# A change to a kernel

A Trainium2 kernel in raw Bass. Each change is traced through the code before it is run; then its result is given, and at the end why.

## The inputs

From the reference program:

~~~python
kernel_name = 'mk_flamingo_gated_d1_seqx_r4_57fc34'
~~~

The reference program's inputs, by name, type and shape:

~~~text
x: float32 [4, 512, 256]
ctx_2048: float32 [4, 512, 512]
mask_BxS2_ik0: int32 [4, 512]
g_xattn: float32 [1]
g_ffn: float32 [1]
L0_xattn_b: float32 [1]
L0_ffn_w_gate: int32 [768, 256]
L0_ffn_w_up: int32 [768, 256]
L0_ffn_w_down: int32 [256, 768]
~~~

## The kernel

This version passes the check below. Parts that the changes do not touch are left out, as marked.

~~~python
from contextlib import ExitStack
import concourse.bass as bass
from concourse import mybir
F32 = mybir.dt.float32
F16 = mybir.dt.float16
BF16 = mybir.dt.bfloat16
I32 = mybir.dt.int32
ALU = mybir.AluOpType
ACT = mybir.ActivationFunctionType
AX = mybir.AxisListType
P = 128
NH, DH = 8, 32
HG = P // DH
NG = NH // HG
NPART = 3
Q_BY_DMA = 2
N_BY_DMA = (0, 1, 2, 3, 4, 5, 6)
LN_EPS = 1e-5
MASK_STEP = -1e30
W_SCALE = 1.0 / 127.0
W_LIMIT = 2047.0
H_SHRINK = 1.0 / 8.0
SQUARES = 512
WARM_UP = (4, 3, 3, 3, 3, 3, 3, 3)
FIRST_WARM_UP = 14
K_LIMIT = 1300.0
SHUT_OUT = -42496.0
WIDE = "wide_"
FILL_FROM = 1
ON_ACT = ((1, 1), (2, 0), (2, 1), (3, 0), (3, 1))
class Plan:
    def __init__(self, steps, n_early, early_banks, banks, emptied_by):
        self.emptied_by = emptied_by
        self.nth, self.of_kind, self.fill, self.who, self.rank = {}, {}, {}, [], []
        self.banks, self.before, last = [], [], {}
        for place, step in enumerate(steps):
# ... lines 37 to 41 left out
            if engine is not None:
# ... lines 43 to 49 left out
                self.rank.append(self.who.count(engine))
    def bank(self, step):
        return self.banks[self.fill[step]]
    def filled(self, step):
        return self.fill[step] + 1
    def emptied(self, step):
        n = self.fill[step]
        return self.emptied_by[self.who[n]], self.rank[n]
    def last_user(self, step):
        n = self.before[self.fill[step]]
        return None if n is None else (self.emptied_by[self.who[n]], self.rank[n])
    def early_users(self, bank):
        mine = [n for n, b in enumerate(self.banks) if b == bank]
        return [(self.emptied_by[who], max(self.rank[n] for n in mine if self.who[n] == who))
                for who in self.emptied_by if any(self.who[n] == who for n in mine)]
def emptied_by_engine(kind, step):
    if kind in ("mask_t", "k_stack", "flag_sum", "row_max", "attn_t", "k_block", "fill_t"):
        return "act" if kind == "k_stack" and step[1:] in ON_ACT else "dve"
    if kind in ("mask_rows", "max_t", "q_wide", "n_t", "weigh"):
        return "act"
    if kind == "q_stack":
        return "dve" if step[1:] == (1, 1) else "act"
    if kind == "w_wide":
        return "act" if step[1] % 2 else "dve"
    return None
STATS_PAIRS = {(1, 2): (2, 3), (1, 4): (4, 5), (1, 6): (6, 7)}
def stats_of(which, r):
    first = r - r % 2
    return first if which == 1 and r in STATS_PAIRS.get((1, first), ()) else r
def halves_of(step):
    kind, which, r = step
    return (r,) if kind.startswith(WIDE) else STATS_PAIRS.get((which, r), (r,))
def norm1_on_pool(step):
    return step[0] == "norm1" and step[1] in (2, 3, 4, 5, 6, 7)
CODES = {"br": "bias_row", "mc": "mask_cast", "mt": "mask_t", "eb": "exp_bias", "fr": "fill_row", "ft": "fill_t",
         "wu": "warm_up", "wc": "w_cast", "wn": "w_turn", "sq": "squares", "ck": "check", "fs": "flag_sum",
         "ys": "y_scale", "sa": "stats1", "sb": "stats2", "na": "norm1", "nb": "norm2", "ha": "high1", "hb": "high2",
         "la": "low1", "lb": "low2", "du": "dup", "kp": "k_parts", "kr": "k_rest", "ks": "k_stack", "qs": "q_stack",
         "qn": "q_turn", "rm": "row_max", "mx": "max_t", "sc": "scores", "ws": "weigh",
         "at": "attn_t", "nt": "n_t", "nn": "n_turn", "hi": "hidden", "pr": "product",
         "hs": "h_split", "do": "down", "fi": "finish", "jp": "jump"}
ORDER = {
    "sp": """
        qn2 wn1 qn3 wn0 nn0 wn2 qn4 nn1 qn5 nn2 nn3 qn6 fi0 qn7 nn4 nn5 fi1 nn6 fi2 fi3 fi4 fi5 fi6 fi7""",
    "pe": """
        ks0 mt qs0.0 wu5 wu0 qs0.1 rm0.0 rm0.1 wu7 rm0.2 qs1.0 rm0.3 mx0 rm1.0 qs1.1 rm1.1 wu3 sc0.0 sc0.1 rm1.2 sc0.2
        ft sc0.3 rm1.3 wu6 ws0 ks1.0 mx1 wu2 at0.0 ks1.1 at0.1 sc1.0 rm2.0 rm2.1 wu4 rm2.2 sc1.1 rm2.3 sc1.2 sc1.3
        rm3.0 rm3.1 mx2 ws1 rm3.2 sc2.0 rm3.3 sc2.1 at1.0 sc2.2 at1.1 mx3 sc2.3 wu1 sc3.0 sc3.1 hi0.0 ws2 hi0.1 hi0.2
        at2.0 at2.1 sc3.2 hi0.3 ks2.0 hi0.4 rm4.0 ks2.1 hi0.5 do0.0 do0.1 sc3.3 rm4.1 do0.2 rm4.2 hi1.0 hi1.1 do0.3
        rm4.3 hi1.2 ws3 hi1.3 mx4 hi1.4 at3.0 sc4.0 hi1.5 rm5.0 at3.1 sc4.1 do0.4 do0.5 ks3.0 sc4.2 hi2.0 sc4.3 rm5.1
        hi2.1 ws4 hi2.2 rm5.2 hi2.3 at4.0 ks3.1 do1.0 hi2.4 rm5.3 at4.1 do1.1 do1.2 mx5 do1.3 hi2.5 rm6.0 hi3.0 do1.4
        rm6.1 sc5.0 do1.5 hi3.1 sc5.1 hi3.2 sc5.2 rm7.0 hi3.3 sc5.3 rm6.2 hi3.4 ws5 rm6.3 do2.0 do2.1 at5.0 mx6 hi3.5
        at5.1 do2.2 sc6.0 hi4.0 rm7.1 sc6.1 rm7.2 sc6.2 hi4.1 sc6.3 rm7.3 hi4.2 ws6 mx7 do2.3 hi4.3 do2.4 sc7.0 hi4.4
        do2.5 sc7.1 at6.0 at6.1 do3.0 hi4.5 sc7.2 sc7.3 hi5.0 do3.1 hi5.1 do3.2 ws7 hi5.2 hi5.3 at7.0 at7.1 do3.3
        do3.4 do3.5 hi5.4 hi5.5 do4.0 fs do4.1 do4.2 hi6.0 do4.3 hi6.1 do4.4 do4.5 hi6.2 hi6.3 do5.0 do5.1 hi6.4 nt7
        hi6.5 do5.2 hi7.0 do5.3 hi7.1 do5.4 do5.5 hi7.2 hi7.3 do6.0 do6.1 hi7.4 do6.2 do6.3 hi7.5 do6.4 do6.5 do7.0
        do7.1 do7.2 do7.3 do7.4 do7.5""",
    "dve": """
        sa0 kp0 br na0 mc kr0 sa1 du0 ks0 mt na1 sa2 rm0.0 du1 eb rm0.1 rm0.2 rm0.3 fr rm1.0 kp1 du2 sa4 rm1.1 rm1.2
        ft rm1.3 sa6 ks1.0 du3 at0.0 at0.1 rm2.0 rm2.1 rm2.2 sb0 rm2.3 rm3.0 kp2 kp3 rm3.1 du4 rm3.2 rm3.3 at1.0 at1.1
        sb1 pr0.0 pr0.1 at2.0 pr0.2 at2.1 pr0.3 rm4.0 sb2 pr0.4 pr0.5 rm4.1 ys du5 pr1.0 rm4.2 pr1.1 pr1.2 rm4.3 pr1.3
        du6 at3.0 pr1.4 rm5.0 at3.1 du7 pr1.5 sb3 rm5.1 pr2.0 pr2.1 fi0 rm5.2 pr2.2 at4.0 pr2.3 rm5.3 pr2.4 at4.1
        rm6.0 pr2.5 sb4 pr3.0 pr3.1 rm6.1 pr3.2 rm7.0 rm6.2 fi1 pr3.3 rm6.3 at5.0 pr3.4 at5.1 pr3.5 pr4.0 rm7.1 rm7.2
        sb5 rm7.3 pr4.1 ck pr4.2 pr4.3 fi2 pr4.4 at6.0 pr4.5 at6.1 sb6 pr5.0 pr5.1 pr5.2 at7.0 at7.1 pr5.3 fi3 pr5.4
        sb7 pr5.5 pr6.0 fs pr6.1 fi4 pr6.2 pr6.3 pr6.4 pr6.5 pr7.0 pr7.1 fi5 pr7.2 pr7.3 pr7.4 pr7.5 fi6 jp fi7""",
    "act": """
        ha0 qs0.0 eb ha1 qs0.1 wc0 qs1.0 ha2 wc1 mx0 qs1.1 sc0.0 sc0.1 ha3 sc0.2 sc0.3 wc2 ws0 ha4 mx1 ks1.1 sc1.0 sq0
        sc1.1 sc1.2 sc1.3 hb0 mx2 ws1 sc2.0 sc2.1 sc2.2 mx3 sc2.3 sq1 ha5 sc3.0 sq2 hi0.0 sc3.1 ws2 hi0.1 ha6 hb1
        hi0.2 hs0.0 hs0.1 hi0.3 ks2.0 sc3.2 hi0.4 hs0.2 hs0.3 ks2.1 hi0.5 sc3.3 sq3 hi1.0 hs0.4 hs0.5 ha7 sq4 hi1.1
        hi1.2 hs1.0 hb2 ws3 hi1.3 hs1.1 mx4 hi1.4 sc4.0 hi1.5 hs1.2 sc4.1 hs1.3 ks3.0 hs1.4 sc4.2 sc4.3 hi2.0 hi2.1
        hb3 ws4 hi2.2 hi2.3 hs1.5 hs2.0 hs2.1 ks3.1 hi2.4 hs2.2 sq5 hs2.3 mx5 hi2.5 sq6 sq7 hi3.0 hs2.4 sc5.0 hi3.1
        hs2.5 sc5.1 hi3.2 hs3.0 hs3.1 sc5.2 sc5.3 hi3.3 hs3.2 hb4 hi3.4 ws5 sq8 hs3.3 mx6 hi3.5 sq9 sc6.0 hs3.4 hi4.0
        sc6.1 hs3.5 sc6.2 hi4.1 sc6.3 hi4.2 ws6 hs4.0 mx7 hb5 hi4.3 hs4.1 hs4.2 sc7.0 sc7.1 hi4.4 hs4.3 hi4.5 sc7.2
        sc7.3 hi5.0 hs4.4 hs4.5 hi5.1 ws7 hi5.2 hb6 hs5.0 hs5.1 hi5.3 hs5.2 hs5.3 hi5.4 hi5.5 hs5.4 hi6.0 hs5.5 hi6.1
# ... lines 124 to 151 left out
def narrow_orders(NC):
    orders = {engine: [step_of(code, NC - 1) for code in codes.split()] for engine, codes in ORDER.items()}
    steps = []
    for engine in ("pe", "dve", "act", "pool", "sp"):
        known = set(steps)
        steps += [step for step in orders[engine] if step not in known and step[0] != "norm1"]
    steps += sorted(step for engine in ("dve", "pool") for step in orders[engine] if step[0] == "norm1")
    return orders, steps, steps.index(("hidden", 0, 0))
def wide_steps(B, MT, NC):
    R = 2 * B
# ... lines 162 to 181 left out
def flamingo_block_kernel(nc, x, ctx, mask, g_xattn, g_ffn, attn_b, w_gate, w_up, w_down, out):
    B, S, D = x.shape
    SK = ctx.shape[1]
    HID = w_gate.shape[0]
    QT, NC, MT, KD = S // P, SK // P, HID // P, D // P
    LAST = NC - 1
    NT, R, SH = B * QT, 2 * B, S // 2
    assert (NH * DH, ctx.shape[2], D, QT, NC) == (D, 2 * D, 256, 4, 4)
    Q_SCALE = DH ** -0.5
    stack = ExitStack()
    with stack:
        def sb(name, shape, dt):
            return stack.enter_context(nc.sbuf_tensor(name, shape, dt))
        def sem(name):
            return stack.enter_context(nc.semaphore(name))
# ... lines 197 to 199 left out
        NLB = 4
# ... lines 201 to 206 left out
        NPB = 8
# ... lines 208 to 214 left out
        NHB = 4
# ... lines 216 to 224 left out
        sum_cols = sb("sum_cols", [P, NG, DH], F32)
        head_rows = sb("head_rows", [P, NH], BF16)
        max_sel = sb("max_sel", [P, NH, P], BF16)
        ones_b = sb("ones_b", [P, P], BF16)
        neg_half = sb("neg_half", [P, 4], F32)
        gates = sb("gates", [P, 3], F32)
        tanh_g = sb("tanh_g", [P, 2], F32)
        y_scale = sb("y_scale", [P, 1], F32)
        stats = sb("stats", [P, 2 * R, 2, 6], F32)
        mv = sb("mv", [P, 2 * R, 2, 3], F32)
        var_eps = sb("var_eps", [P, 2 * R, 2], F32)
        rstd = sb("rstd", [P, 2 * R, 2], F32)
        neg_mean = sb("neg_mean", [P, 2 * R, 2], F32)
# ... lines 238 to 244 left out
        NSUMS = 3 * MT * D // SQUARES + 1
        square_sums = sb("square_sums", [P, NSUMS], F32)
        dump = kv_rest[:, 1:LAST, :].rearrange("p c d -> p (c d)").rearrange("p (b d) -> p b d", b=B)
        NZERO = B * NC + NSUMS
# ... lines 249 to 259 left out
        NF = B - FILL_FROM
# ... lines 261 to 272 left out
        q_wide = q_mem[:, NC * NH * P:NC * NH * P + NG * S].rearrange("p (g s) -> p g s", g=NG)
# ... lines 274 to 280 left out
        ps = stack.enter_context(nc.psum_tensor("ps", [P, 8, 512], F32))
        WORK, SCORES, O_BANK, HID_BANKS, Y_BANK = (0, 1), (2, 3), 4, (5, 6), 7
        def bank32(n):
            return ps[:, n, :]
        def y_tile(r, t):
            return bank32(SCORES[t])[:, 0:D] if r == R - 1 else bank32(Y_BANK)[:, t * D:(t + 1) * D]
        def bank16(n):
            return ps[:, n, :].bitcast(F16)
        def bankb(n):
            return ps[:, n, :].bitcast(BF16)
        WIDE_SUMS = bank32(HID_BANKS[0])[:, 0:SH]
        x_loaded = [sem(f"x_loaded{r}") for r in range(R)]
        kv_loaded = [sem(f"kv_loaded{b}") for b in range(B)]
        kv_rest_loaded = sem("kv_rest_loaded")
        mask_row_loaded, bias_row_ready = sem("mask_row_loaded"), sem("bias_row_ready")
        fill_row_ready = sem("fill_row_ready")
        mask_loaded, gates_loaded = sem("mask_loaded"), sem("gates_loaded")
        w_loaded = [sem(f"w_loaded{i}") for i in range(3)]
        pool_done = sem("pool_done")
        CONSTS = 14 + NPART
        selector_ready = sem("selector_ready")
        zeros_written = sem("zeros_written")
        tanh_ready = sem("tanh_ready")
        dve_done = sem("dve_done")
        mask_cast, bias_split = sem("mask_cast"), sem("bias_split")
        key_bias_ready, exp_bias_ready = sem("key_bias_ready"), sem("exp_bias_ready")
# ... lines 307 to 313 left out
        w_cast, w_wide_cast = sem("w_cast"), sem("w_wide_cast")
        work_filled = sem("work_filled")
        emptied_by = {"dve": sem("work_emptied_dve"), "act": sem("work_emptied_act")}
# ... lines 317 to 331 left out
        plan = Plan(steps + wide, n_early, WORK + HID_BANKS, WORK, emptied_by)
# ... lines 333 to 335 left out
        def ln_slot(kind, which, r):
            pre = WIDE if kind.startswith(WIDE) else ""
            return norm_place[f"{pre}norm{which}", r] % NLB
        def norm_before(kind, which, r):
            pre = WIDE if kind.startswith(WIDE) else ""
            place = norm_place[f"{pre}norm{which}", r]
            return None if place < NLB else norms[place - NLB]
        def small(which, r):
            return (which - 1) * R + r
        def wait_normed(eng, stats_step):
            kind, which, r = stats_step
            step = (kind.replace("stats", f"norm{which}"), r)
            if step in plan.nth:
                eng.wait_ge(normed1 if which == 1 else normed2, plan.nth[step] + 1)
        def wait_norm_used(eng, kind, which, r):
# ... lines 351 to 358 left out
            elif w == 1:
                if (WIDE + "q_wide", p // 2, NG - 1) in plan.nth:
                    eng.wait_ge(work_filled, plan.filled((WIDE + "q_wide", p // 2, NG - 1)))
            else:
                eng.wait_ge(work_filled, plan.filled((WIDE + "n_t", p)))
        def norm_parts(step):
            kind, which, r = step
            slot = ln_slot(kind, which, r)
            if which == 2:
                n = r % 2
                return norm32[:, slot, :, :], norm16[:, n, :, 0, :], norm16[:, n, :, 1, :]
            full = norm32[:, slot, :, :].rearrange("p t (h d) -> p (t h) d", h=NH)
            return full, q_parts[:, r % NLB, :, 0, 0, :], q_parts[:, r % NLB, :, 0, 1, :]
        def key_parts(b):
            full = kv[:, b, 0:D].rearrange("p (h d) -> p h d", h=NH).unsqueeze(2).to_broadcast((P, NH, 2, DH))
            return full, k_parts[:, b % 2, :, 0, :, :], k_parts[:, b % 2, :, 1, :, :]
        def mask_blocks(step, table):
            return table.rearrange("p (b c) k -> p b c k", c=NC)[:, step[1], :, :]
        def chunk_kv(b, c):
            return kv[:, b, :] if c == LAST else kv_rest[:, c, :]
        def q_stack_out(step):
            _, b, qt = step
            return (q_stacks[:, b, qt, :, :],
                    bank16(plan.bank(step)).rearrange("p (h k) -> p h k", h=NH))
        def k_half_out(step):
            _, b, g = step
            return (k_stacks[:, b, g * HG:(g + 1) * HG, :],
                    bank32(plan.bank(step)).rearrange("p (h k) -> p h k", h=HG))
        def wide_weights_out(step):
            wh, part = divmod(step[1], 2)
            w, half = divmod(wh, 2)
            M2 = MT // 2
            got = bank32(plan.bank(step))[:, 0:M2 * P].rearrange("p (m k) -> p m k", m=M2)
            if w < 2:
                return (w_gu_t32[:, w, half, part * M2 * P:(part + 1) * M2 * P]
                        .rearrange("p (m k) -> p m k", m=M2), got)
            return w_d_t32[:, part * M2:(part + 1) * M2, half * P:(half + 1) * P], got
        block = stack.enter_context(nc.Block())
        def load_x(eng, r):
            eng.dma_start(x_sb[:, 2 * r:2 * r + 2, :],
                          x[r // 2, (r % 2) * SH:(r % 2 + 1) * SH, :].rearrange("(t p) d -> p t d", p=P)
                          ).then_inc(x_loaded[r], 16)
        def load_kv(eng, b):
            eng.dma_start(kv[:, b, :], ctx[b, LAST * P:SK, :]).then_inc(kv_loaded[b], 16)
        @block.sync
        def _(sp):
            load_x(sp, 0)
            load_kv(sp, 0)
            load_x(sp, 1)
            load_x(sp, 2)
            load_kv(sp, 1)
            load_x(sp, 3)
            for n, g in enumerate((g_xattn, g_ffn, attn_b)):
                sp.dma_start(gates[:, n:n + 1], g.partition_broadcast(P)).then_inc(gates_loaded, 16)
            for i, w in ((0, w_gate), (1, w_up)):
                sp.dma_start(w_raw[:, i, :].rearrange("p (m d) -> p m d", d=D),
                             w.rearrange("(m p) d -> p m d", p=P)).then_inc(w_loaded[i], 16)
            load_x(sp, 4)
            load_kv(sp, 2)
            load_x(sp, 5)
# ... lines 419 to 423 left out
            def store_last(t):
                sp.wait_ge(last_finished, t + 1)
                row = (R - 1) % 2 * SH + t * P
                sp.dma_start(out[(R - 1) // 2, row:row + P, :], x_sb[:, 2 * (R - 1) + t, :]).then_inc(last_stored, 16)
            def store_rows(r, done):
                sp.dma_start(out[r // 2, (r % 2) * SH:(r % 2 + 1) * SH, :].rearrange("(t p) d -> p t d", p=P),
                             x_sb[:, 2 * r:2 * r + 2, :]).then_inc(done, 16)
            def run(steps):
                for step in steps:
                    kind = step[0].removeprefix(WIDE)
                    if kind == "w_turn":
                        i = step[1]
                        sp.wait_ge(w_cast, i + 1)
                        out_t = w_gu_t[:, i, :, :, :] if i < 2 else w_d_t[:, :, :, :]
                        sp.dma_start_transpose(out_t.rearrange("p a b k -> p (a b) k"), w16[:, i, :]
                                               ).then_inc(w_turned[i], 16)
                    elif kind == "n_turn":
                        r = step[1]
                        sp.wait_ge(norm_high, plan.nth["high", 2, r] + 1)
                        sp.wait_ge(norm_low, plan.nth["low", 2, r] + 1)
                        if r >= 2:
                            sp.wait_ge(hid_filled, (r - 1) * MT)
                        sp.dma_start_transpose(
                            n_t16[:, r % 2, :, :, :].rearrange("p t k s -> p (t k) s"),
                            norm16[:, r % 2, :, :, :].rearrange("p t l d -> p (t l d)")).then_inc(n_turned[r], 16)
                    elif kind == "q_turn":
                        r = step[1]
                        sp.wait_ge(q_doubled, r + 1)
                        for t in range(2):
                            qt = 2 * (r % 2) + t
                            sp.dma_start_transpose(
                                q_stacks[:, r // 2, qt, :, :],
                                q_parts[:, r % NLB, t * NH:(t + 1) * NH, :, :, :].rearrange("p h a l d -> p (h a l d)")
                            ).then_inc(q_turned[2 * r + t], 16)
                    elif kind == "load":
                        b = step[1]
                        for r in (2 * b, 2 * b + 1):
                            load_x(sp, r)
                        if b >= 1:
                            used = plan.nth[WIDE + "weigh_d", b - 1, 1, NG - 1, NC - 1]
                            sp.wait_ge(weighed, used + 1)
                        sp.dma_start(kv_rest[:, :, :], ctx[b, 0:LAST * P, :].rearrange("(c p) d -> p c d", p=P)
                                     ).then_inc(kv_rest_loaded, 16)
                    elif kind == "finish":
                        r = step[1]
                        sp.wait_ge(y_read, plan.nth[step] + 1)
                        store_rows(r, stored)
# ... lines 471 to 486 left out
        def _(pool):
            pool.memset(ones_b[:, :], 1.0).then_inc(pool_done, 1)
            for m in (bias_row[:, :, :], fill_row[:, :], ident32[:, :], ident16[:, :], identb[:, :], sum_cols[:, :, :]):
                pool.memset(m, 0.0).then_inc(pool_done, 1)
            pool.memset(neg_half[:, :], -0.5).then_inc(pool_done, 1)
            pool.memset(ones32[:, :], 1.0).then_inc(pool_done, 1)
            pool.memset(head_rows[:, :], 0.0).then_inc(pool_done, 1)
            pool.wait_ge(pool_done, 10)
            for m in (ident32, ident16, identb):
                pool.affine_select(out=m[:, :], in_=m[:, :], compare_op=ALU.not_equal, fill=1.0, base=0,
                                   pattern=[[-1, P]], channel_multiplier=1).then_inc(pool_done, 1)
            pool.affine_select(out=sum_cols[:, :, :], in_=sum_cols[:, :, :], compare_op=ALU.not_equal, fill=1.0,
                               base=0, pattern=[[-1, NG], [1, DH]], channel_multiplier=0).then_inc(pool_done, 1)
            for part in range(NPART):
                if part:
                    pool.wait_ge(pool_done, 14 + part)
                pool.affine_select(out=head_rows[:, :], in_=head_rows[:, :], compare_op=ALU.not_equal, fill=1.0,
                                   base=-NH * part, pattern=[[-1, NH]], channel_multiplier=1).then_inc(pool_done, 1)
            def run(steps):
                for step in steps:
                    kind = step[0].removeprefix(WIDE)
                    if kind == "stats":
                        halves = halves_of(step)
                        at = slice(small(step[1], halves[0]), small(step[1], halves[-1]) + 1)
                        pool.wait_ge(var_ready, plan.nth[step] + 1)
                        pool.tensor_tensor(rstd[:, at, :], var_eps[:, at, :],
                                           neg_half[:, 0:2 * len(halves)].rearrange("p (h t) -> p h t", t=2),
                                           ALU.pow).then_inc(rstd_ready, 1)
                    elif kind == "norm1" and norm1_on_pool(step):
                        r = step[1]
                        slot = ln_slot(step[0], 1, r)
                        pool.wait_ge(rstd_ready, plan.nth["stats", 1, stats_of(1, r)] + 1)
                        wait_norm_used(pool, step[0], 1, r)
                        pool.wait_ge(normed1, plan.nth[step])
                        for i in range(2):
                            ins = pool.tensor_scalar(norm32[:, slot, i, :], x_sb[:, 2 * r + i, :],
                                                     neg_mean[:, small(1, r), i:i + 1], rstd[:, small(1, r), i:i + 1],
                                                     ALU.add, ALU.mult)
                        ins.then_inc(normed1, 1)
                    elif kind == "norm2":
                        r = step[1]
                        slot = ln_slot(step[0], 2, r)
                        pre = step[0].replace("norm2", "stats")
                        pool.wait_ge(rstd_ready, plan.nth[pre, 2, r] + 1)
                        wait_norm_used(pool, step[0], 2, r)
                        for i in range(2):
                            ins = pool.tensor_scalar(norm32[:, slot, i, :], x_sb[:, 2 * r + i, :],
                                                     neg_mean[:, small(2, r), i:i + 1], rstd[:, small(2, r), i:i + 1],
                                                     ALU.add, ALU.mult)
                        ins.then_inc(normed2, 1)
                    elif kind == "low":
                        pool.wait_ge(norm_high, plan.nth["high", step[1], step[2]] + 1)
                        full, high, low = norm_parts(step)
                        pool.tensor_tensor(low, full, high, ALU.subtract).then_inc(norm_low, 1)
                    elif kind == "k_parts" and step[1]:
                        b = step[1]
                        pool.wait_ge(k_high, b + 1)
                        full, high, low = key_parts(b)
                        pool.tensor_tensor(low, full, high, ALU.subtract).then_inc(k_low, 1)
                    elif kind == "attn_t":
                        n = plan.nth[step]
                        t = step[1] * QT + step[2]
                        pool.wait_ge(*plan.emptied(step))
                        pool.tensor_tensor(x_sb[:, t, :], x_sb[:, t, :], attn[:, n % 2, :],
                                           ALU.add).then_inc(x1_ready, 1)
                    elif kind == "h_split":
                        _, r, m = step
                        n = r * MT + m
                        pool.wait_ge(h_high, n + 1)
                        pool.tensor_tensor(h16[:, r % 2, m, 1, :], h32[:, n % NHB, :], h16[:, r % 2, m, 0, :],
                                           ALU.subtract).then_inc(h_low, 1)
# ... lines 558 to 564 left out
                pool.wait_ge(y_read, R)
                run(wide)
        @block.scalar
        def _(act):
            act.dma_start(mask_row[:, :], mask[:, LAST * P:SK]).then_inc(mask_row_loaded, 16)
            act.dma_start(mask_raw[:, :], mask.rearrange("b (c k) -> (b c) k", k=P)).then_inc(mask_loaded, 16)
            act.wait_ge(pool_done, CONSTS)
            act.activation(max_sel16[:, :, :], head_rows[:, :].unsqueeze(2).to_broadcast((P, NH, P)), ACT.Copy
                           ).then_inc(selector_ready, 1)
            def run(steps):
                for step in steps:
                    kind, is_wide = step[0].removeprefix(WIDE), step[0].startswith(WIDE)
                    if kind == "high":
# ... lines 578 to 580 left out
                        if old >= 0:
# ... lines 582 to 586 left out
                            else:
                                act.wait_ge(work_filled, plan.filled(
                                    ("q_stack", old // 2, 2 * (old % 2) + 1) if which == 1 else ("n_t", old)))
                        full, high, _ = norm_parts(step)
                        act.activation(high, full, ACT.Copy).then_inc(norm_high, 1)
                        if step == ("high", 1, 1):
                            act.wait_ge(gates_loaded, 48)
                            act.activation(tanh_g[:, :], gates[:, 0:2], ACT.Tanh).then_inc(tanh_ready, 1)
                    elif kind == "exp_bias":
                        act.wait_ge(gates_loaded, 48)
                        act.wait_ge(shut_out_ready, 1)
                        act.activation(exp_bias[:, :], exp_bias[:, :], ACT.Identity, scale=MASK_STEP, bias=gates[:, 2:3]
                                       ).then_inc(shut_out_added, 1)
                        act.wait_ge(shut_out_added, 1)
                        act.activation(exp_bias[:, :], exp_bias[:, :], ACT.Relu, scale=-1.0, bias=gates[:, 2:3]
                                       ).then_inc(shut_out_added, 1)
                    elif kind == "mask_parts":
                        act.activation(max_sel[:, :, :], head_rows[:, :].unsqueeze(2).to_broadcast((P, NH, P)),
                                       ACT.Copy).then_inc(selector_ready, 1)
                    elif kind == "mask_rows":
                        act.wait_ge(zeros_written, 3)
                        act.wait_ge(work_filled, plan.filled(step))
                        act.activation(mask_blocks(step, bias_rows)[0:NPART, :, :],
                                       bankb(plan.bank(step))[0:NPART, 0:4 * P].rearrange("p (c k) -> p c k", k=P),
                                       ACT.Copy).then_inc(emptied_by["act"], 1)
                    elif kind == "q_stack" and emptied_by_engine(kind, step) == "act":
                        act.wait_ge(work_filled, plan.filled(step))
                        act.activation(*q_stack_out(step), ACT.Copy).then_inc(emptied_by["act"], 1)
                    elif kind == "k_stack" and emptied_by_engine(kind, step) == "act":
                        act.wait_ge(work_filled, plan.filled(step))
                        act.activation(*k_half_out(step), ACT.Copy).then_inc(emptied_by["act"], 1)
                    elif kind == "w_wide" and emptied_by_engine(kind, step) == "act":
                        act.wait_ge(work_filled, plan.filled(step))
                        dst, src = wide_weights_out(step)
                        act.activation(dst, src, ACT.Copy).then_inc(emptied_by["act"], 1)
                    elif kind == "w_cast":
                        i = step[1]
                        act.wait_ge(w_loaded[i], 16)
                        act.activation(w16[:, i, :], w_raw[:, i, :], ACT.Copy).then_inc(w_cast, 1)
                    elif kind == "squares":
                        i, n = step[1], plan.nth[step]
# ... lines 628 to 641 left out
                    elif kind == "q_wide":
                        act.wait_ge(work_filled, plan.filled(step))
                        act.activation(q_wide[:, step[2], :], bank32(plan.bank(step)),
                                       ACT.Copy).then_inc(emptied_by["act"], 1)
                    elif kind == "max_t":
                        n = plan.nth[step]
                        act.wait_ge(work_filled, plan.filled(step))
                        if is_wide:
                            act.activation(max_rows[:, n % 2, :], bankb(plan.bank(step))[:, 0:SH],
                                           ACT.Copy).then_inc(emptied_by["act"], 1)
                        else:
                            act.activation(max_rows16[:, n % 2, :], bank16(plan.bank(step))[:, 0:SH],
                                           ACT.Copy).then_inc(emptied_by["act"], 1)
                    elif kind == "scores":
                        b, c, j = step[1], step[4], plan.nth[step]
# ... lines 657 to 726 left out
        def _(dve):
            count = [0]
            def mine(ins):
                ins.then_inc(dve_done, 1)
                count[0] += 1
            def wait_mine():
                dve.wait_ge(dve_done, count[0])
            def mask_steps(step):
                dve.wait_ge(work_filled, plan.filled(step))
                dve.tensor_copy(mask_k[:, :], bank32(plan.bank(step))[:, 0:B * NC]).then_inc(emptied_by["dve"], 1)
                dve.wait_ge(*plan.emptied(step))
                dve.tensor_scalar(exp_bias[:, :], last_mask, -1.0, 1.0, ALU.mult, ALU.add).then_inc(shut_out_ready, 1)
                mine(dve.tensor_scalar(checks[:, 0:B * NC], mask_k[:, :], 0.0, None, ALU.not_equal))
                mine(dve.tensor_scalar(checks[:, NZERO:NZERO + B], last_mask, 1.0, None, ALU.is_ge))
            def exp_bias_steps():
                dve.wait_ge(shut_out_added, 2)
                dve.tensor_scalar(exp_bias[:, :], exp_bias[:, :], -1.0, None, ALU.mult).then_inc(exp_bias_ready, 1)
# ... lines 744 to 759 left out
            def finish_rows(r, place):
                dve.wait_ge(down_done, MT * (place + 1))
                rows = x_sb[:, 2 * r:2 * r + 2, :]
                dve.scalar_tensor_tensor(out=rows, in0=bank32(Y_BANK).rearrange("p (t d) -> p t d", t=2),
                                         scalar=y_scale[:, 0:1], in1=rows, op0=ALU.mult, op1=ALU.add
                                         ).then_inc(y_read, 1)
            def finish_last(t, done):
                if t == 0:
                    dve.wait_ge(first_rows_done, 1)
                else:
                    dve.wait_ge(down_done, MT * R)
                rows = x_sb[:, 2 * (R - 1) + t, :]
                return dve.scalar_tensor_tensor(out=rows, in0=y_tile(R - 1, t), scalar=y_scale[:, 0:1], in1=rows,
                                                op0=ALU.mult, op1=ALU.add).then_inc(done, 1)
            def run(steps):
                for step in steps:
# ... lines 776 to 815 left out
                        r = step[1]
                        dve.wait_ge(norm_low, plan.nth["low", 1, r] + 1)
                        src, dst = (q_parts[:, r % NLB, :, a, :, :].rearrange("p h l d -> p h (l d)")
                                    for a in range(2))
                        dve.tensor_copy(dst, src).then_inc(q_doubled, 1)
                    elif kind == "bias_row":
                        dve.wait_ge(pool_done, 10)
                        dve.wait_ge(mask_row_loaded, 16)
                        dve.tensor_scalar(bias_row[0:1, :, :], mask_row[0:1, :].unsqueeze(1), -SHUT_OUT, SHUT_OUT, ALU.mult, ALU.add
                                          ).then_inc(bias_row_ready, 1)
                    elif kind == "fill_row":
                        dve.wait_ge(pool_done, 10)
                        dve.wait_ge(mask_row_loaded, 16)
                        mine(dve.tensor_reduce(neg_count[:, :], mask_row[:, :], AX.X, ALU.add, negate=True))
                        wait_mine()
                        mine(dve.reciprocal(share[:, :], neg_count[:, :]))
                        wait_mine()
                        dve.tensor_scalar(fill_row[0:B, :], mask_row[:, :], 1.0, share[:, 0:1], ALU.subtract, ALU.mult
                                          ).then_inc(fill_row_ready, 1)
                    elif kind == "fill_t":
                        dve.wait_ge(work_filled, plan.filled(step))
                        dve.tensor_tensor(fillers[:, :, :],
                                          bank32(plan.bank(step))[:, 0:NF * P].rearrange("p (b k) -> p b k", b=NF),
                                          last_mask[:, FILL_FROM:B].unsqueeze(2).to_broadcast((P, NF, P)),
                                          ALU.mult).then_inc(emptied_by["dve"], 1)
                    elif kind == "mask_cast":
                        dve.wait_ge(mask_loaded, 16)
# ... lines 843 to 854 left out
                    elif kind == "k_parts":
# ... lines 856 to 858 left out
                        if b >= 2:
                            dve.wait_ge(work_filled, plan.filled(("k_stack", b - 2) if b - 2 < FILL_FROM else ("k_stack", b - 2, 1)))
                        dve.tensor_scalar(high, full, K_LIMIT, -K_LIMIT, ALU.min, ALU.max).then_inc(k_high, 1)
                    elif kind == "check":
# ... lines 863 to 873 left out
                    elif kind == "flag_sum":
                        dve.wait_ge(work_filled, plan.filled(step))
                        counts = bank32(plan.bank(step))
                        mine(dve.tensor_reduce(verdict[:, 0:1], counts[0:1, 0:NZERO], AX.X, ALU.add))
                        dve.tensor_reduce(verdict[:, 1:2], counts[0:1, NZERO:NZERO + B], AX.X, ALU.min
                                          ).then_inc(emptied_by["dve"], 1)
                        wait_mine()
                        dve.wait_ge(*plan.emptied(step))
                        mine(dve.scalar_tensor_tensor(out=verdict[:, 2:3], in0=verdict[:, 1:2], scalar=1.0,
                                                      in1=verdict[:, 0:1], op0=ALU.is_lt, op1=ALU.add))
# ... lines 884 to 886 left out
                    elif kind == "q_stack" and emptied_by_engine(kind, step) == "dve":
                        dve.wait_ge(work_filled, plan.filled(step))
                        dve.tensor_copy(*q_stack_out(step)).then_inc(emptied_by["dve"], 1)
                    elif kind == "k_stack" and emptied_by_engine(kind, step) == "dve":
                        dve.wait_ge(work_filled, plan.filled(step))
                        if len(step) == 2:
                            dve.tensor_copy(k_stacks[:, step[1], :, :],
# ... lines 894 to 1015 left out
        def _(pe):
            pe.wait_ge(pool_done, 1)
            for _ in range(FIRST_WARM_UP):
                pe.matmul(bank32(Y_BANK), ones_b[:, :], ones_b[:, :].unsqueeze(1).to_broadcast((P, HG, P)),
                          start=True, stop=True)
            pe.wait_ge(pool_done, CONSTS)
            def open_work(step):
                last = plan.last_user(step)
                if last is not None:
                    pe.wait_ge(*last)
                return plan.bank(step)
            def run(steps):
                for step in steps:
# ... lines 1029 to 1033 left out
                        pe.transpose(bank32(n)[:, 0:B * NC], mask_f[:, :], ident32[0:B * NC, 0:B * NC]
                                     ).then_inc(work_filled, 1)
                    elif kind == "warm_up":
                        for _ in range(WARM_UP[step[1]]):
                            pe.matmul(bank32(Y_BANK), ones_b[:, :], ones_b[:, :].unsqueeze(1).to_broadcast((P, HG, P)),
                                      start=True, stop=True)
                    elif kind == "flag_sum":
                        n = open_work(step)
                        pe.wait_ge(checks_made, 1)
                        pe.matmul(bank32(n)[0:1, 0:NZERO + B], ones32[:, 0:1], checks[:, :], start=True, stop=True
                                  ).then_inc(work_filled, 1)
                    elif kind == "mask_rows":
                        n = open_work(step)
# ... lines 1047 to 1060 left out
                    elif kind == "k_stack":
# ... lines 1062 to 1069 left out
                        else:
                            pe.wait_ge(*plan.emptied(("fill_t",)))
                            for j in range(HG):
                                src = k_parts[:, b % 2, step[2] * HG + j, :, :, :].rearrange("p l a d -> p (l a d)")
# ... lines 1074 to 1335 left out
_INS = ['x', 'ctx_2048', 'mask_BxS2_ik0', 'g_xattn', 'g_ffn', 'L0_xattn_b', 'L0_ffn_w_gate', 'L0_ffn_w_up',
        'L0_ffn_w_down']
_OUTS = [((4, 512, 256), 'float32')]
def kernel(**inputs):
# ... lines 1340 to 1345 left out
    for name in _INS:
        a = _np.ascontiguousarray(inputs[name])
        arrays[f"in_{name}_dram"] = a
        args.append(nc.dram_tensor(f"in_{name}_dram", a.shape, _mybir.dt.from_np(a.dtype), kind="ExternalInput").ap())
    for i, (shape, dtype) in enumerate(_OUTS):
        dt = _mybir.dt.from_np(_np.dtype(dtype))
        args.append(nc.dram_tensor(f"out_{i}_dram", shape, dt, kind="ExternalOutput").ap())
# ... lines 1353 to 1357 left out
~~~

## The check

Each version is built for the chip and then run in the instruction-level simulator with its race detector on. The run must end, and the outputs must be finite and agree with the reference within bounds. A version can fail by a data race, a semaphore race, a deadlock, NaN or inf, wrong values, a read of memory that it has not written, or a refusal by the build. The simulator fills memory that was never written with NaN and refuses most reads of bytes that still belong to an earlier tile.

## Change 1, to the kernel above

~~~diff
--- before.py
+++ after.py
@@ -65,7 +65,7 @@
 def emptied_by_engine(kind, step):
     if kind in ("mask_t", "k_stack", "flag_sum", "row_max", "attn_t", "k_block", "fill_t"):
         return "act" if kind == "k_stack" and step[1:] in ON_ACT else "dve"
-    if kind in ("mask_rows", "max_t", "q_wide", "n_t", "weigh"):
+    if kind in ("mask_rows", "gates", "max_t", "q_wide", "n_t", "weigh"):
         return "act"
     if kind == "q_stack":
         return "dve" if step[1:] == (1, 1) else "act"
@@ -82,7 +82,7 @@
 def norm1_on_pool(step):
     return step[0] == "norm1" and step[1] in (2, 3, 4, 5, 6, 7)
 CODES = {"br": "bias_row", "mc": "mask_cast", "mt": "mask_t", "eb": "exp_bias", "fr": "fill_row", "ft": "fill_t",
-         "wu": "warm_up", "wc": "w_cast", "wn": "w_turn", "sq": "squares", "ck": "check", "fs": "flag_sum",
+         "gt": "gates", "wu": "warm_up", "wc": "w_cast", "wn": "w_turn", "sq": "squares", "ck": "check", "fs": "flag_sum",
          "ys": "y_scale", "sa": "stats1", "sb": "stats2", "na": "norm1", "nb": "norm2", "ha": "high1", "hb": "high2",
          "la": "low1", "lb": "low2", "du": "dup", "kp": "k_parts", "kr": "k_rest", "ks": "k_stack", "qs": "q_stack",
          "qn": "q_turn", "rm": "row_max", "mx": "max_t", "sc": "scores", "ws": "weigh",
@@ -92,18 +92,18 @@
     "sp": """
         qn2 wn1 qn3 wn0 nn0 wn2 qn4 nn1 qn5 nn2 nn3 qn6 fi0 qn7 nn4 nn5 fi1 nn6 fi2 fi3 fi4 fi5 fi6 fi7""",
     "pe": """
-        ks0 mt qs0.0 wu5 wu0 qs0.1 rm0.0 rm0.1 wu7 rm0.2 qs1.0 rm0.3 mx0 rm1.0 qs1.1 rm1.1 wu3 sc0.0 sc0.1 rm1.2 sc0.2
-        ft sc0.3 rm1.3 wu6 ws0 ks1.0 mx1 wu2 at0.0 ks1.1 at0.1 sc1.0 rm2.0 rm2.1 wu4 rm2.2 sc1.1 rm2.3 sc1.2 sc1.3
-        rm3.0 rm3.1 mx2 ws1 rm3.2 sc2.0 rm3.3 sc2.1 at1.0 sc2.2 at1.1 mx3 sc2.3 wu1 sc3.0 sc3.1 hi0.0 ws2 hi0.1 hi0.2
-        at2.0 at2.1 sc3.2 hi0.3 ks2.0 hi0.4 rm4.0 ks2.1 hi0.5 do0.0 do0.1 sc3.3 rm4.1 do0.2 rm4.2 hi1.0 hi1.1 do0.3
-        rm4.3 hi1.2 ws3 hi1.3 mx4 hi1.4 at3.0 sc4.0 hi1.5 rm5.0 at3.1 sc4.1 do0.4 do0.5 ks3.0 sc4.2 hi2.0 sc4.3 rm5.1
-        hi2.1 ws4 hi2.2 rm5.2 hi2.3 at4.0 ks3.1 do1.0 hi2.4 rm5.3 at4.1 do1.1 do1.2 mx5 do1.3 hi2.5 rm6.0 hi3.0 do1.4
-        rm6.1 sc5.0 do1.5 hi3.1 sc5.1 hi3.2 sc5.2 rm7.0 hi3.3 sc5.3 rm6.2 hi3.4 ws5 rm6.3 do2.0 do2.1 at5.0 mx6 hi3.5
-        at5.1 do2.2 sc6.0 hi4.0 rm7.1 sc6.1 rm7.2 sc6.2 hi4.1 sc6.3 rm7.3 hi4.2 ws6 mx7 do2.3 hi4.3 do2.4 sc7.0 hi4.4
-        do2.5 sc7.1 at6.0 at6.1 do3.0 hi4.5 sc7.2 sc7.3 hi5.0 do3.1 hi5.1 do3.2 ws7 hi5.2 hi5.3 at7.0 at7.1 do3.3
-        do3.4 do3.5 hi5.4 hi5.5 do4.0 fs do4.1 do4.2 hi6.0 do4.3 hi6.1 do4.4 do4.5 hi6.2 hi6.3 do5.0 do5.1 hi6.4 nt7
-        hi6.5 do5.2 hi7.0 do5.3 hi7.1 do5.4 do5.5 hi7.2 hi7.3 do6.0 do6.1 hi7.4 do6.2 do6.3 hi7.5 do6.4 do6.5 do7.0
-        do7.1 do7.2 do7.3 do7.4 do7.5""",
+        ks0 mt gt qs0.0 wu5 wu0 qs0.1 rm0.0 rm0.1 wu7 rm0.2 qs1.0 rm0.3 mx0 rm1.0 qs1.1 rm1.1 wu3 sc0.0 sc0.1 rm1.2
+        sc0.2 ft sc0.3 rm1.3 wu6 ws0 ks1.0 mx1 wu2 at0.0 ks1.1 at0.1 sc1.0 rm2.0 rm2.1 wu4 rm2.2 sc1.1 rm2.3 sc1.2
+        sc1.3 rm3.0 rm3.1 mx2 ws1 rm3.2 sc2.0 rm3.3 sc2.1 at1.0 sc2.2 at1.1 mx3 sc2.3 wu1 sc3.0 sc3.1 hi0.0 ws2 hi0.1
+        hi0.2 at2.0 at2.1 sc3.2 hi0.3 ks2.0 hi0.4 rm4.0 ks2.1 hi0.5 do0.0 do0.1 sc3.3 rm4.1 do0.2 rm4.2 hi1.0 hi1.1
+        do0.3 rm4.3 hi1.2 ws3 hi1.3 mx4 hi1.4 at3.0 sc4.0 hi1.5 rm5.0 at3.1 sc4.1 do0.4 do0.5 ks3.0 sc4.2 hi2.0 sc4.3
+        rm5.1 hi2.1 ws4 hi2.2 rm5.2 hi2.3 at4.0 ks3.1 do1.0 hi2.4 rm5.3 at4.1 do1.1 do1.2 mx5 do1.3 hi2.5 rm6.0 hi3.0
+        do1.4 rm6.1 sc5.0 do1.5 hi3.1 sc5.1 hi3.2 sc5.2 rm7.0 hi3.3 sc5.3 rm6.2 hi3.4 ws5 rm6.3 do2.0 do2.1 at5.0 mx6
+        hi3.5 at5.1 do2.2 sc6.0 hi4.0 rm7.1 sc6.1 rm7.2 sc6.2 hi4.1 sc6.3 rm7.3 hi4.2 ws6 mx7 do2.3 hi4.3 do2.4 sc7.0
+        hi4.4 do2.5 sc7.1 at6.0 at6.1 do3.0 hi4.5 sc7.2 sc7.3 hi5.0 do3.1 hi5.1 do3.2 ws7 hi5.2 hi5.3 at7.0 at7.1
+        do3.3 do3.4 do3.5 hi5.4 hi5.5 do4.0 fs do4.1 do4.2 hi6.0 do4.3 hi6.1 do4.4 do4.5 hi6.2 hi6.3 do5.0 do5.1 hi6.4
+        nt7 hi6.5 do5.2 hi7.0 do5.3 hi7.1 do5.4 do5.5 hi7.2 hi7.3 do6.0 do6.1 hi7.4 do6.2 do6.3 hi7.5 do6.4 do6.5
+        do7.0 do7.1 do7.2 do7.3 do7.4 do7.5""",
     "dve": """
         sa0 kp0 br na0 mc kr0 sa1 du0 ks0 mt na1 sa2 rm0.0 du1 eb rm0.1 rm0.2 rm0.3 fr rm1.0 kp1 du2 sa4 rm1.1 rm1.2
         ft rm1.3 sa6 ks1.0 du3 at0.0 at0.1 rm2.0 rm2.1 rm2.2 sb0 rm2.3 rm3.0 kp2 kp3 rm3.1 du4 rm3.2 rm3.3 at1.0 at1.1
@@ -113,8 +113,8 @@
         sb5 rm7.3 pr4.1 ck pr4.2 pr4.3 fi2 pr4.4 at6.0 pr4.5 at6.1 sb6 pr5.0 pr5.1 pr5.2 at7.0 at7.1 pr5.3 fi3 pr5.4
         sb7 pr5.5 pr6.0 fs pr6.1 fi4 pr6.2 pr6.3 pr6.4 pr6.5 pr7.0 pr7.1 fi5 pr7.2 pr7.3 pr7.4 pr7.5 fi6 jp fi7""",
     "act": """
-        ha0 qs0.0 eb ha1 qs0.1 wc0 qs1.0 ha2 wc1 mx0 qs1.1 sc0.0 sc0.1 ha3 sc0.2 sc0.3 wc2 ws0 ha4 mx1 ks1.1 sc1.0 sq0
-        sc1.1 sc1.2 sc1.3 hb0 mx2 ws1 sc2.0 sc2.1 sc2.2 mx3 sc2.3 sq1 ha5 sc3.0 sq2 hi0.0 sc3.1 ws2 hi0.1 ha6 hb1
+        ha0 qs0.0 eb gt ha1 qs0.1 wc0 qs1.0 ha2 wc1 mx0 qs1.1 sc0.0 sc0.1 ha3 sc0.2 sc0.3 wc2 ws0 ha4 mx1 ks1.1 sc1.0
+        sq0 sc1.1 sc1.2 sc1.3 hb0 mx2 ws1 sc2.0 sc2.1 sc2.2 mx3 sc2.3 sq1 ha5 sc3.0 sq2 hi0.0 sc3.1 ws2 hi0.1 ha6 hb1
         hi0.2 hs0.0 hs0.1 hi0.3 ks2.0 sc3.2 hi0.4 hs0.2 hs0.3 ks2.1 hi0.5 sc3.3 sq3 hi1.0 hs0.4 hs0.5 ha7 sq4 hi1.1
         hi1.2 hs1.0 hb2 ws3 hi1.3 hs1.1 mx4 hi1.4 sc4.0 hi1.5 hs1.2 sc4.1 hs1.3 ks3.0 hs1.4 sc4.2 sc4.3 hi2.0 hi2.1
         hb3 ws4 hi2.2 hi2.3 hs1.5 hs2.0 hs2.1 ks3.1 hi2.4 hs2.2 sq5 hs2.3 mx5 hi2.5 sq6 sq7 hi3.0 hs2.4 sc5.0 hi3.1
@@ -228,6 +228,8 @@
         ones_b = sb("ones_b", [P, P], BF16)
         neg_half = sb("neg_half", [P, 4], F32)
         gates = sb("gates", [P, 3], F32)
+        gate_row = sb("gate_row", [1, 3], F32)
+        ones_row = sb("ones_row", [1, P], F32)
         tanh_g = sb("tanh_g", [P, 2], F32)
         y_scale = sb("y_scale", [P, 1], F32)
         stats = sb("stats", [P, 2 * R, 2, 6], F32)
@@ -297,7 +299,7 @@
         mask_loaded, gates_loaded = sem("mask_loaded"), sem("gates_loaded")
         w_loaded = [sem(f"w_loaded{i}") for i in range(3)]
         pool_done = sem("pool_done")
-        CONSTS = 14 + NPART
+        CONSTS = 15 + NPART
         selector_ready = sem("selector_ready")
         zeros_written = sem("zeros_written")
         tanh_ready = sem("tanh_ready")
@@ -408,8 +410,6 @@
             load_x(sp, 2)
             load_kv(sp, 1)
             load_x(sp, 3)
-            for n, g in enumerate((g_xattn, g_ffn, attn_b)):
-                sp.dma_start(gates[:, n:n + 1], g.partition_broadcast(P)).then_inc(gates_loaded, 16)
             for i, w in ((0, w_gate), (1, w_up)):
                 sp.dma_start(w_raw[:, i, :].rearrange("p (m d) -> p m d", d=D),
                              w.rearrange("(m p) d -> p m d", p=P)).then_inc(w_loaded[i], 16)
@@ -490,8 +490,9 @@
                 pool.memset(m, 0.0).then_inc(pool_done, 1)
             pool.memset(neg_half[:, :], -0.5).then_inc(pool_done, 1)
             pool.memset(ones32[:, :], 1.0).then_inc(pool_done, 1)
+            pool.memset(ones_row[:, :], 1.0).then_inc(pool_done, 1)
             pool.memset(head_rows[:, :], 0.0).then_inc(pool_done, 1)
-            pool.wait_ge(pool_done, 10)
+            pool.wait_ge(pool_done, 11)
             for m in (ident32, ident16, identb):
                 pool.affine_select(out=m[:, :], in_=m[:, :], compare_op=ALU.not_equal, fill=1.0, base=0,
                                    pattern=[[-1, P]], channel_multiplier=1).then_inc(pool_done, 1)
@@ -499,7 +500,7 @@
                                base=0, pattern=[[-1, NG], [1, DH]], channel_multiplier=0).then_inc(pool_done, 1)
             for part in range(NPART):
                 if part:
-                    pool.wait_ge(pool_done, 14 + part)
+                    pool.wait_ge(pool_done, 15 + part)
                 pool.affine_select(out=head_rows[:, :], in_=head_rows[:, :], compare_op=ALU.not_equal, fill=1.0,
                                    base=-NH * part, pattern=[[-1, NH]], channel_multiplier=1).then_inc(pool_done, 1)
             def run(steps):
@@ -568,6 +569,8 @@
         def _(act):
             act.dma_start(mask_row[:, :], mask[:, LAST * P:SK]).then_inc(mask_row_loaded, 16)
             act.dma_start(mask_raw[:, :], mask.rearrange("b (c k) -> (b c) k", k=P)).then_inc(mask_loaded, 16)
+            for n, g in enumerate((g_xattn, g_ffn, attn_b)):
+                act.dma_start(gate_row[0:1, n:n + 1], g.unsqueeze(0)).then_inc(gates_loaded, 16)
             act.wait_ge(pool_done, CONSTS)
             act.activation(max_sel16[:, :, :], head_rows[:, :].unsqueeze(2).to_broadcast((P, NH, P)), ACT.Copy
                            ).then_inc(selector_ready, 1)
@@ -590,10 +593,13 @@
                         full, high, _ = norm_parts(step)
                         act.activation(high, full, ACT.Copy).then_inc(norm_high, 1)
                         if step == ("high", 1, 1):
-                            act.wait_ge(gates_loaded, 48)
+                            act.wait_ge(*plan.emptied(("gates",)))
                             act.activation(tanh_g[:, :], gates[:, 0:2], ACT.Tanh).then_inc(tanh_ready, 1)
+                    elif kind == "gates":
+                        act.wait_ge(work_filled, plan.filled(step))
+                        act.activation(gates[:, :], bank32(plan.bank(step))[:, 0:3], ACT.Copy).then_inc(emptied_by["act"], 1)
                     elif kind == "exp_bias":
-                        act.wait_ge(gates_loaded, 48)
+                        act.wait_ge(*plan.emptied(("gates",)))
                         act.wait_ge(shut_out_ready, 1)
                         act.activation(exp_bias[:, :], exp_bias[:, :], ACT.Identity, scale=MASK_STEP, bias=gates[:, 2:3]
                                        ).then_inc(shut_out_added, 1)
@@ -819,12 +825,12 @@
                                     for a in range(2))
                         dve.tensor_copy(dst, src).then_inc(q_doubled, 1)
                     elif kind == "bias_row":
-                        dve.wait_ge(pool_done, 10)
+                        dve.wait_ge(pool_done, 11)
                         dve.wait_ge(mask_row_loaded, 16)
                         dve.tensor_scalar(bias_row[0:1, :, :], mask_row[0:1, :].unsqueeze(1), -SHUT_OUT, SHUT_OUT, ALU.mult, ALU.add
                                           ).then_inc(bias_row_ready, 1)
                     elif kind == "fill_row":
-                        dve.wait_ge(pool_done, 10)
+                        dve.wait_ge(pool_done, 11)
                         dve.wait_ge(mask_row_loaded, 16)
                         mine(dve.tensor_reduce(neg_count[:, :], mask_row[:, :], AX.X, ALU.add, negate=True))
                         wait_mine()
@@ -1037,6 +1043,11 @@
                         for _ in range(WARM_UP[step[1]]):
                             pe.matmul(bank32(Y_BANK), ones_b[:, :], ones_b[:, :].unsqueeze(1).to_broadcast((P, HG, P)),
                                       start=True, stop=True)
+                    elif kind == "gates":
+                        n = open_work(step)
+                        pe.wait_ge(gates_loaded, 48)
+                        pe.matmul(bank32(n)[:, 0:3], ones_row[:, :], gate_row[:, :], start=True, stop=True
+                                  ).then_inc(work_filled, 1)
                     elif kind == "flag_sum":
                         n = open_work(step)
                         pe.wait_ge(checks_made, 1)
~~~

### Trace

1. The hunks in order.
   - `emptied_by_engine`: kind "gates" is emptied by "act".
   - `CODES`: "gt" maps to "gates".
   - `ORDER["pe"]`: `gt` after `mt`, the rest rewrapped. `ORDER["act"]`: `gt` after `eb`, before `ha1`.
   - New SBUF buffers `gate_row` [1,3] and `ones_row` [1,128], both F32.
   - `CONSTS` goes from 14 to 15 + NPART.
   - SP loses the three broadcast DMAs into `gates`.
   - Pool gains a memset of `ones_row`; waits 10→11 and 14+part→15+part.
   - ACT gains three DMAs into `gate_row`, incrementing `gates_loaded`.
   - ACT: the waits in `high 1 1` and `exp_bias` become `plan.emptied(("gates",))`; a new "gates" branch copies PSUM to `gates`.
   - DVE: `bias_row` and `fill_row` wait for 11.
   - PE: a new "gates" branch, a matmul of `ones_row` and `gate_row`.

2. Pool counts. In order: `ones_b` 1; six zero memsets 7; `neg_half` 8; `ones32` 9; `ones_row` 10; `head_rows` 11. The wait for 11 covers all. Three identity selects give 14, `sum_cols` 15, head part 0 gives 16. Part 1 waits 15+1 = 16, then 17; part 2 waits 17, then 18. `CONSTS` = 15 + 3 = 18. The counts agree. PE waits `CONSTS` before its run, so `ones_row` is written before the matmul.

3. Other users of `pool_done` printed: `pe.wait_ge(pool_done, 1)` is met by `ones_b`, still first. DVE's two waits for 11 cover `bias_row` and `fill_row` memsets. Any wait on `pool_done` in unprinted lines, if it used a literal, is not altered by the diff; a literal there cannot be examined.

4. Matmul operands. `ones_row[:, :]` is [1,128], stationary: K=1, M=128. `gate_row[:, :]` is [1,3], moving: K=1, N=3. Output `bank32(n)[:, 0:3]` is [128,3] F32. The Trainium skill gives lhsT.T @ rhs, so every partition p gets 1.0 * gate_row[0, n]. Both operands start at partition 0, both F32, output within one bank. `flag_sum` uses fp32 operands the same way with `ones32`. Accuracy: fp32 times 1.0 with one term, no sum to round.

5. The DMAs. `gate_row[0:1, n:n + 1]` is [1,1]; `g.unsqueeze(0)` makes [1,1] if g has shape [1]. The old `g.partition_broadcast(P)` into `gates[:, n:n + 1]` ([P,1]) implies g is one-dimensional with one element: a broadcast of P over [1] gives [P,1]. So the shapes match. Does an AP have `unsqueeze`? `mask_row[0:1, :].unsqueeze(1)` and `key_parts` use it on SBUF APs; the DRAM arguments come from `.ap()`, the same class of AP. Position 0 is a valid place for a new axis. Size 4 bytes on one descriptor; ACT is an HWDGE issuer with no cast.

6. `gates_loaded`: three DMAs of 16 each, 48 in all. PE waits 48, the full sum, so no partial set can meet it. The increments come only from these three in the printed code; the SP ones are gone. The two former waiters on ACT now wait on the emptied semaphore. Does any other engine wait on `gates_loaded`? DVE's `y_scale` waits presumably through `tanh_ready`, in unprinted lines; a wait there for 48 would still be met and reads `tanh_g`, not `gates`, by name.

7. Plan registration. `narrow_orders` collects "pe" steps first, so `("gates",)` enters `steps` once; the ACT entry is already known. What tuple does `step_of("gt", ...)` give? Its body is left out; for "mt", "ft", "fs" and "eb" there are no numbers, and the code uses `("fill_t",)`, so "gt" gives `("gates",)` by that pattern. "mt" may carry extra handling, but "gates" has no digit to trigger the STATS-like suffix.

8. Order of banks. Fills follow the PE order: ks0 0, mt 1, gt 2, qs0.0 3, qs0.1 4. Each narrow early fill is assigned a bank out of `WORK + HID_BANKS`; inserting one shifts later assignments, but both `bank(step)` and `last_user` derive from the same plan. Which banks the early ones rotate through is in the left-out `__init__` lines. `early_users` covers HID bank reuse by rank. Y_BANK, used by warm-ups, is separate.

9. Rank against actual ACT order. `self.rank.append(self.who.count(engine))` ranks by fill order (PE order), while `emptied_by["act"]` counts increments in ACT issue order. PE fills emptied by ACT, in order: gt, qs0.0, qs0.1, qs1.0, mx0, qs1.1 to DVE or ACT, and so on. ACT's order is: ha0, qs0.0, eb, gt, ha1, qs0.1. So ACT empties qs0.0 before gt, whereas PE fills gt before qs0.0. Does that agree?

10. In the passing code the order on both is qs0.0, qs0.1, qs1.0, mx0, qs1.1: consistent. Here the rank of gt counts as the first ACT emptying and qs0.0 as the second. `who.count(engine)` may be taken after the append of `who`, giving gt rank 1 and qs0.0 rank 2; `pe.wait_ge(*last)` with rank as a threshold and `plan.emptied` as a completion wait fit that.

11. Consequence on ACT. Queue: qs0.0 increments `work_emptied_act` to 1. Then `eb` waits `plan.emptied(("gates",))`, that is ≥ 1, which qs0.0's increment meets. But `gt`, which writes `gates`, comes after `eb` in the ACT order. So `exp_bias` reads `gates[:, 2:3]` as the bias before anything has written it.

12. Is there another writer of `gates`? The SP DMAs were removed and the only write is `act.activation(gates[:, :], ...)` in the "gates" branch. Is the ORDER string executed as written? `run(steps)` walks the list in order, and `orders[engine]` is the codes split; so `eb` precedes `gt`. Does `exp_bias` get stopped by `shut_out_ready`? That comes from DVE's `mask_steps` after `mt`, which does not depend on gates. So it goes through.

13. Could the wait deadlock instead? Only if the rank of gt exceeded 1 when `eb` is reached. gt is the first ACT-emptied fill in PE order: ks0 has `step[1:]` = (0,), not in `ON_ACT`, so DVE; mt is DVE. So rank 1 and qs0.0 supplies it. Does qs0.0 wait on gt? It waits `work_filled` ≥ its fill, after PE's gt matmul, which needs only the gate DMAs and constants. No cycle.

14. What is read: `gates` was never written, so the simulator holds NaN there. The `exp_bias` activation takes that as its bias. The same bytes are written later by gt on the same engine, in order behind the read. A race on `gates` is possible to report too, since read and later write on ACT have no semaphore, though the queue is strict FIFO and the read comes first. The semaphore itself is one engine's counter in issue order, so its value is not ambiguous.

15. Secondary effect: the wrong rank also misplaces PE's waits on a bank's last user. A later fill over gt's bank would wait ≥ 1, a count that `qs0.0` meets before gt is read.

16. Forecast: the certain and earliest fault is the read of unwritten `gates` by `exp_bias`, ahead of `gt` in ACT's order, with its wait met by `qs0.0`. A NaN arising downstream of the same read ranks below.

Verdict before the run: it reads memory that it has not written, or goes out of bounds (chance of passing: 4 in 100).

### Result

The version read memory that it had not written, or went out of bounds.

~~~text
RuntimeError: Attempt to read data for sbuf tensor gates (id: 36) accessed memory that's uninitialized
~~~

## Trying a fix

Step 11 found this: the message's uninitialized `gates` is the bias read by `exp_bias`. Step 9's order mismatch lets `qs0.0` supply `gt`'s count. Moving `gt` only before `eb` would leave that mismatch; ACT must empty `gt` before `qs0.0`, as PE fills them.

~~~diff
--- before.py
+++ after.py
@@ -114,5 +114,5 @@
         sb7 pr5.5 pr6.0 fs pr6.1 fi4 pr6.2 pr6.3 pr6.4 pr6.5 pr7.0 pr7.1 fi5 pr7.2 pr7.3 pr7.4 pr7.5 fi6 jp fi7""",
     "act": """
-        ha0 qs0.0 eb gt ha1 qs0.1 wc0 qs1.0 ha2 wc1 mx0 qs1.1 sc0.0 sc0.1 ha3 sc0.2 sc0.3 wc2 ws0 ha4 mx1 ks1.1 sc1.0
+        ha0 gt qs0.0 eb ha1 qs0.1 wc0 qs1.0 ha2 wc1 mx0 qs1.1 sc0.0 sc0.1 ha3 sc0.2 sc0.3 wc2 ws0 ha4 mx1 ks1.1 sc1.0
         sq0 sc1.1 sc1.2 sc1.3 hb0 mx2 ws1 sc2.0 sc2.1 sc2.2 mx3 sc2.3 sq1 ha5 sc3.0 sq2 hi0.0 sc3.1 ws2 hi0.1 ha6 hb1
         hi0.2 hs0.0 hs0.1 hi0.3 ks2.0 sc3.2 hi0.4 hs0.2 hs0.3 ks2.1 hi0.5 sc3.3 sq3 hi1.0 hs0.4 hs0.5 ha7 sq4 hi1.1
~~~

The first ACT emptying is now `gt`, so count 1 means that `gates` is written before `exp_bias` and the tanh read it, and `qs0.0` again matches its rank. `ha0` stays in front, so the chain through `du0` does not wait for `gt`. PE's `gt` needs only gate loads, constants and likely a fresh bank. The remaining risk is the shifted bank assignment in left-out lines, or an unprinted reader of `gates`. Chance of passing: 86 in 100.

The patched version passed the check.

The run confirms that the reordered version passes; it was not run on a chip. The patch cures the fault: `gt` now supplies the first ACT emptying. It gives up no part of the change, and PE already filled `gt` before `qs0.0`. The run does not test the claim that moving `gt` only before `eb` would fall short. "likely a fresh bank" and the chain through `du0` rest on left-out lines.

## Why change 1 failed

The deciding rule comes from the code: a wait's threshold is a step's rank in fill order, while the semaphore counts emptyings in the order in which the engine runs them, so a count stands for its step only where the two orders agree. Before the change the bias was protected by `act.wait_ge(gates_loaded, 48)`, which counted the DMAs that wrote it. A chip would be harmed too: the same queue and wait let `eb` use whatever bytes the bias held.

The trace in hindsight. The forecast was right, and step 11 decided it. The counts of step 2 (11, 15, 18) recount correctly.



Step 14 is false in "read and later write on ACT have no semaphore" for the first bias read: `act.wait_ge(shut_out_added, 1)` waits for that activation before `gt` is reached. The second read has no such printed wait.

Steps 7, 8 and 10 rested on left-out `step_of` and `__init__`, step 6 guessed at `y_scale`, and step 5 inferred the gate shape. The result fits a threshold of 1, as step 10 supposed. The patched version lacks the misrank behind step 15, since PE and ACT both take `gt` before `qs0.0`.

To carry over. When a step is added to a plan that turns fill order into semaphore thresholds, check that the emptying engine runs its steps in that same order and that every reader of the result waits for the step that writes it and, on the same engine, is queued after it.
